# A change to a kernel

A Trainium2 kernel in Tile for eight cores. Each change is traced through the code before it is run; then its result is given, and at the end why.

## The inputs

From the reference program:

~~~python
kernel_name = 'mk_sandwich_d1_jaxref_r4_2e5e98'
~~~

The reference program's inputs, by name, type and shape, before any split over the cores:

~~~text
L0_attn_hidden: bfloat16 [8, 512, 256]
L0_attn_norm1_w: bfloat16 [256]
L0_attn_norm2_w: bfloat16 [256]
L0_attn_g_wq: bfloat16 [256, 256]
L0_attn_g_kv_down: bfloat16 [256, 64]
L0_attn_g_k_up: bfloat16 [64, 64]
L0_attn_g_v_up: bfloat16 [64, 64]
L0_attn_g_wo: bfloat16 [256, 256]
L0_attn_l_wq: bfloat16 [256, 256]
L0_attn_l_wk: bfloat16 [256, 64]
L0_attn_l_wv: bfloat16 [256, 64]
L0_attn_l_wo: bfloat16 [256, 256]
L0_ffn_gate_w: bfloat16 [256, 8]
L0_ffn_w1: bfloat16 [8, 256, 1024]
L0_ffn_w2: bfloat16 [8, 1024, 256]
L0_ffn_w3: bfloat16 [8, 256, 1024]
~~~

## The kernel

This version passes the check below. Parts that the changes do not touch are left out, as marked.

~~~python
from contextlib import ExitStack
import numpy as np
import ml_dtypes
from concourse import mybir
import concourse.bass as bass
from concourse.replica_groups import (
    PhysicalAddress,
    get_dma_mask_from_physical,
    logical_to_physical_core_id,
)
F = mybir.dt.float32
R = mybir.dt.float32r
B = mybir.dt.bfloat16
ALU = mybir.AluOpType
ACT = mybir.ActivationFunctionType
AX = mybir.AxisListType
CORES = ("core_a", "core_b", "hbm")
def input_shard_spec():
    return {"L0_attn_hidden": (CORES, None, None)}
def _consts():
    r = np.arange(128)
    f = np.zeros((128, 512), np.float32)
# ... lines 23 to 30 left out
    for li, base in enumerate((1e6, 1e4)):
# ... lines 32 to 35 left out
        for d in range(16):
            tab[d] = c[d // 2]
            tab[16 + d] = -s[d // 2] if d % 2 == 0 else s[d // 2]
        tabs[:, 512 * li : 512 * li + 512] = np.tile(tab, (4, 1))
    k = np.arange(128)[:, None]
    q = np.arange(192)[None, :]
    m = np.zeros((128, 1002), np.float32)
    m[:, 1000] = np.arange(128) + 1
# ... lines 44 to 46 left out
    m[:, 704:832] = np.eye(128)
    m[:, 832:992] = np.arange(1, 161)[None]
    m[:, 992:1000] = np.arange(8)[None]
    m[:, 320:448] = ((q >= k) & (q - k < 64))[:, :128]
    m[:, 0:128] = (q[:, :128] >= k)
    m[:, 128:320] = (q >= k) & (q - k < 64)
    return f, sel, tabs, m.astype(ml_dtypes.bfloat16)
def kernel(tc, ins, outs):
# ... lines 55 to 60 left out
    I = {k[3:]: v for k, v in ins.items()}
    G, V, S, T = nc.gpsimd, nc.vector, nc.scalar, nc.tensor
    with ExitStack() as es:
        P = es.enter_context(tc.sbuf_pool(name="sb", bufs=1))
        pid = nc.sync.partition_id()
        D = es.enter_context(tc.tile_pool(name="dr", bufs=1, space=bass.MemoryType.DRAM))
        NCH = 2
        CW = 4 // NCH
        every = D.tile([NCH, 8, 128 * CW, 256], B, name="every", addr_space="Local")
        cc = es.enter_context(tc.collective(replica_groups=[list(range(8))], shared_outs=[every[:]], sems=NCH))
        x = P.tile([128, 4, 256], B, name="x")
        mk = P.tile([128, 1002], B, name="mk")
        w1 = P.tile([128, 8, 2, 1024], B, name="w1")
        w3 = P.tile([128, 8, 2, 1024], B, name="w3")
        w2 = P.tile([128, 8, 8, 256], B, name="w2")
        gw_b = P.tile([128, 2, 8], B, name="gw_b")
        bias = P.tile([128, 4], F, name="bias")
        tmp4 = P.tile([128, 4], F, name="tmp4")
        tmp4b = P.tile([128, 4], F, name="tmp4b")
        h = P.tile([128, 4, 256], F, name="h")
        xn = P.tile([128, 4, 256], F, name="xn")
        xsb = P.tile([128, 4, 256], B, name="xsb")
        posm = P.tile([128, 4, 8], F, name="posm")
        pg = P.tile([128, 2, 4, 8], B, name="pg")
        iop = P.tile([128, 2], F, name="iop")
        scr = D.tile([8, 2, 512], B, name="scr", addr_space="Local")
        yo = P.tile([128, 4, 256], B, name="yo")
        fl = P.tile([128, 8], F, name="fl")
        good = P.tile([128, 8], F, name="good")
        flag = P.tile([1, 1], mybir.dt.int32, name="flag")
        V.memset(bias[:, 0:1], 1e-5)
        V.memset(bias[:, 1:2], 1e-6)
        V.memset(bias[:, 2:3], -4.0)
        V.memset(bias[:, 3:4], 1e-11)
        V.memset(fl[:], 0.0)
        def attention(safe):
            with ExitStack() as ph:
                attention_body(safe, ph)
        def attention_body(safe, ph):
            sfx = "r" if safe else ""
            Q = ph.enter_context(tc.sbuf_pool(name="at" + sfx, bufs=1))
            Q2 = ph.enter_context(tc.sbuf_pool(name="at2" + sfx, bufs=2))
            PS = ph.enter_context(tc.psum_pool(name="ps" + sfx, bufs=1))
            big = lambda: PS.tile([128, 2, 512], F, name="big", tag="big", bufs=2)
            side = {}
            def side_pool(name):
                if side:
                    side["cm"].__exit__(None, None, None)
                side["cm"] = tc.psum_pool(name=name + sfx, bufs=1, reuse_waits="tile")
                side["pool"] = side["cm"].__enter__()
            side_pool("ac0")
            ph.callback(lambda: side["cm"].__exit__(None, None, None))
            acc = lambda: side["pool"].tile([128, 512], F, name="acc", tag="acc", bufs=2)
            third = lambda: side["pool"].tile([128, 2, 512], F, name="third", tag="third", bufs=1)
            ndt = lambda: PS.tile([128, 512], F, name="nd", tag="nd", bufs=2)
            wm = Q.tile([128, 128], B, name="wm")
            V.memset(wm[:], 0.5)
            identF = Q.tile([128, 128], F, name="identF")
            ib0 = Q.tile([128, 128], B, name="ib0")
# ... lines 120 to 123 left out
            xv = I["attn_hidden"][0].rearrange("(t p) d -> p t d", p=128)
            if not safe:
                nc.sync.dma_start(out=x[:, 0:2], in_=xv[:, 0:2])
                S.dma_start(out=x[:, 2:4], in_=xv[:, 2:4])
            kvd_b = Q.tile([128, 2, 64], B, name="kvd_b")
            nc.sync.dma_start(out=kvd_b[:], in_=I["attn_g_kv_down"][:, :].rearrange("(k p) n -> p k n", p=128))
            wq_b = Q.tile([128, 2, 2, 256], B, name="wq_b")
            S.dma_start(out=wq_b[:, 0], in_=I["attn_g_wq"][:, :].rearrange("(k p) n -> p k n", p=128))
            nw = Q.tile([128, 2, 2], B, name="nw")
            nc.sync.dma_start(out=nw[:, 0, :], in_=I["attn_norm1_w"][:].rearrange("(k p) -> p k", p=128))
            up_b = Q.tile([64, 2, 64], B, name="up_b")
            nc.sync.dma_start(out=up_b[:, 0, :], in_=I["attn_g_k_up"][:, :])
            nc.sync.dma_start(out=up_b[:, 1, :], in_=I["attn_g_v_up"][:, :])
            cs = Q.tile([128, 384], R, name="cs")
            G.dma_start(out=cs[:], in_=cf_d[:, 128:512])
            tabs = Q.tile([128, 2, 512], F, name="tabs")
            S.dma_start(out=tabs[:, 0], in_=ctab_d[:, 0:512])
            sel = Q.tile([32, 5, 128], R, name="sel")
# ... lines 142 to 145 left out
            wo_b = Q.tile([128, 2, 2, 256], B, name="wo_b")
# ... lines 147 to 151 left out
            lkv_b = Q.tile([128, 2, 2, 64], B, name="lkv_b")
# ... lines 153 to 163 left out
            nwf = Q.tile([128, 2, 2], F, name="nwf")
            wqc = Q.tile([128, 2, 4, 2, 128], R, name="wqc")
            kupv = Q.tile([64, 256], R, name="kupv")
            kvdT = Q.tile([64, 256], R, name="kvdT")
            wkv = Q.tile([128, 2, 256], R, name="wkv")
            wkc = Q.tile([128, 2, 128], R, name="wkc")
            wv = Q.tile([128, 2, 64], R, name="wv")
            wo = Q.tile([128, 2, 2, 256], R, name="wo")
            vp = Q.tile([128, 2, 4, 4, 48], B, name="vp")
            onp = Q.tile([128, 48], B, name="onp")
# ... lines 174 to 176 left out
            G.tensor_copy(kupv[:, 192:256], vp[0:64, 0, 0, 0:2, 0:32])
            def warm(n, where=acc):
                if not safe:
                    ps = where()
                    for _ in range(n):
                        T.matmul(ps[:], wm[:], wm[:].unsqueeze(1).to_broadcast([128, 4, 128]), start=True, stop=True)
            def rotcols(dst, src):
                d = dst.rearrange("p a n (h c) -> p a n h c", h=2)
                G.tensor_copy(d[:, :, :, 0], src)
                dr = d[:, :, :, 1].rearrange("p a n (i two) -> p a n i two", two=2)
                sr = src.rearrange("p a n (i two) -> p a n i two", two=2)
                for w in range(2):
                    G.tensor_copy(dr[:, :, :, :, w], sr[:, :, :, :, 1 - w])
            def wq_build(li):
                rotcols(
                    wqc[:, li].rearrange("p t k (g c) -> p t (k g) c", g=4),
                    wq_b[:, li].rearrange("p k (g t d) -> p t (k g) d", g=4, t=4),
                )
            def v4(ap):
                return ap.rearrange("p (a g c) -> p a g c", a=1, g=4)
            epsI = Q.tile([128, 128], R, name="epsI")
# ... lines 198 to 202 left out
            mv = Q.tile([128, 4, 2], F, name="ln0_mv")
            nm = Q.tile([128, 4], F, name="nm")
            eb = Q.tile([128, 4], F, name="eb")
            ebr = Q.tile([128, 4, 128], R, name="ebr")
            rv = Q.tile([128, 4], F, name="rv")
            rstd = Q.tile([128, 4], F, name="rstd0")
            def pair_stats(out, ins):
                sts = [Q2.tile([128, V.BN_STATS_DIM], F, name="bnst%d" % i, tag="bnst%d" % i) for i in range(len(ins))]
                for st, a in zip(sts, ins):
                    V.bn_stats(out=st[:], in_=a)
                for st, o in zip(sts, out):
                    V.bn_aggr(out=o, in_=st[:])
# ... lines 215 to 224 left out
            def late_setup():
                rsq(rstd[:], mv[:, :, 1], bias[:, 0:1], tmp4[:])
                for t in range(4):
                    G.tensor_scalar(h[:, t], xn[:, t], rstd[:, t : t + 1], None, ALU.mult)
            onerow = am = None
            if safe:
                onerow = Q.tile([128, 128], R, name="onerow")
                am = Q.tile([128, 3, 128], F, name="am")
# ... lines 233 to 239 left out
            def row_maxima(li, qcr, t):
                cols = Q.tile([128, 4, 128], F, name="mxc", tag="mxc")
                V.memset(cols[:], 0.0)
                for i in range(4):
                    for g in range(4):
# ... lines 245 to 249 left out
                        sm = Q2.tile([128, 512], F, name="sm", tag="sm", bufs=1)
# ... lines 251 to 259 left out
                negmax = Q.tile([128, 512], R, name="negmax", tag="negmax")
                V.tensor_scalar(negmax[:], pt[:], -1.0, None, ALU.mult)
                return negmax
            EXP = dict(func=ACT.Exp, bias=0.0 if safe else bias[:, 2:3], scale=0.25)
            def fold_kv():
                pk = fold[:, 0]
                for kt in range(2):
                    T.matmul(pk[0:64, 128 * kt : 128 * kt + 128], kvd_b[:, kt], ib0[:], start=True, stop=True)
                S.activation(out=kvdT[:], in_=pk[0:64, 0:256], func=ACT.Copy)
            def fold_kv2():
                pw = fold[:, 1]
                for kt in range(2):
                    T.matmul(pw[:, 256 * kt : 256 * kt + 256], kvdT[:, 128 * kt : 128 * kt + 128], kupv[:], start=True, stop=True)
                S.activation(out=wkv[:].rearrange("p k c -> p (k c)"), in_=pw, func=ACT.Copy)
            def xt_half(li, xt, src, half):
                one = li == 1 and half == 0
                pa = acc() if half == 0 else ndt()
# ... lines 277 to 287 left out
            def layer(li, xt, h, tail):
                tab = tabs[:, li]
                qcr = Q.tile([128, 5, 512], R, name="qc", tag="qc")
# ... lines 291 to 296 left out
                def qproj(t):
                    for kt in range(2):
                        T.matmul(qb[t], wqc[:, li, t, kt], xt[:, kt], start=kt == 0, stop=kt == 1)
                def square(t):
                    sq = Q2.tile([128, 512], R, name="sq", tag="sq", bufs=3)
                    S.activation(out=sq[:], in_=kb[:] if t == 4 else qb[t], func=ACT.Square)
                    return sq
                def epssq(dst):
                    for u in range(4):
                        T.matmul(dst[:, 128 * u : 128 * u + 128], ebr[:, u], epsI[:], start=u == 0, stop=False, skip_group_check=True)
                def meansq(dst, t, sq, last):
                    off = 128 - 4 * t
                    T.matmul(dst, zsum[:, off : off + 128], sq[:], start=False, stop=last, skip_group_check=True)
                def rsqrt_rows(ss, nm):
                    rt = Q.tile([32, 512], F, name="rt" + nm)
                    rs = Q.tile([32, 512], R, name="rs" + nm)
                    S.activation(out=rt[:], in_=ss[0:32], func=ACT.Ln, bias=bias[0:32, 1:2])
                    S.activation(out=rs[:], in_=rt[:], func=ACT.Exp, scale=-0.5)
                    return rs
                def bcast(t, rs):
                    bc = acc()
                    T.matmul(bc[:], sel[0:20, t], rs[0:20], start=True, stop=True)
                    return bc
                def rope(t):
                    V.tensor_mul(qcr[:, t], qb[t], tab)
# ... lines 322 to 325 left out
                kc = Q2.tile([128, 512], R, name="kc", bufs=1)
# ... lines 327 to 365 left out
                at = Q.tile([128, 2, 512], R, name="at", tag="at")
                wid = (512, 384, 256, 128) if li == 0 else (192, 192, 192, 128)
                segs = ((0,), (1,), (2, 3)) if li == 0 else ((0, 1), (2, 3))
                NS = len(segs)
                nd = {}
                negmax = {}
                def score(t, si, blk, pt, buf):
                    js = segs[si]
                    if safe and si == 0 and blk == 0:
                        negmax[t] = row_maxima(li, qcr, t)
                    sc = buf()
                    o = 0
                    for j in js:
                        for b in range(2):
                            r = slice(64 * blk + 32 * b, 64 * blk + 32 * b + 32)
                            T.matmul(sc[:, b, o : o + wid[j]], qcr[r, 4, 128 * j : 128 * j + 128], qcr[r, t, 128 * j : 128 * j + wid[j]], start=True, stop=not safe)
                            if safe:
                                T.matmul(sc[:, b, o : o + wid[j]], onerow[r, :], negmax[t][r, 128 * j : 128 * j + wid[j]], start=False, stop=True)
                        o += wid[j]
                    S.activation(out=pt[:, 2 * blk : 2 * blk + 2, 0:o], in_=sc[:, :, 0:o], **EXP)
                def mask(si, pt):
                    js = segs[si]
                    if li == 0 and len(js) == 1:
                        pm, m = pt[:, :, 0:128], mk[:, 0:128].unsqueeze(1).to_broadcast([128, 4, 128])
                    elif li == 0:
                        pm = pt[:].rearrange("p g (u c) -> p g u c", u=2)[:, :, :, 0:128]
                        m = mk[:, 0:128].unsqueeze(1).unsqueeze(1).to_broadcast([128, 4, 2, 128])
                    elif si == 0:
                        pm = pt[:].rearrange("p g (u c) -> p g u c", u=2)
                        m = mk[:, 128:320].unsqueeze(1).unsqueeze(1).to_broadcast([128, 4, 2, 192])
                    else:
                        pm, m = pt[:, :, 0:320], mk[:, 128:448].unsqueeze(1).to_broadcast([128, 4, 320])
                    V.tensor_mul(pm, pm, m)
                def pv(t, si, pt, i):
                    pr, tt = t // 2, t % 2
                    if (tt, si, i) == (0, 0, 0):
                        nd[pr] = (ndt(), ndt())
                    lo = 16 if tt == 0 else 0
                    o = 0
                    for j in segs[si]:
                        q0, w = 128 * j, wid[j]
                        for g in range(4):
                            lhs = vp[:, li, j, g, lo : lo + 32] if i == 1 else onp[:, lo : lo + 32]
                            T.matmul(nd[pr][i][32 * g : 32 * g + 32, q0 : q0 + w], lhs, pt[:, g, o : o + w], start=(tt, j) == (0, 0), stop=(tt, j) == (1, 3), skip_group_check=True)
                        o += w
                lds = [Q2.tile([128, 512], F, name="ld", tag="ld", bufs=2) for _ in range(2)]
                def guard(pr):
                    if not safe:
                        V.tensor_reduce(out=fl[:, 2 * li + pr : 2 * li + pr + 1], in_=lds[pr][:], axis=AX.X, op=ALU.max, apply_absolute_value=True)
                def finish(pr, c0, c1, part=3):
                    den, num = nd[pr]
                    ld = lds[pr]
                    c = slice(c0, c1)
                    if part & 1:
                        nd["rec"] = rec = Q2.tile([128, 512], F, name="rec", bufs=1)
                        S.activation(out=ld[:, c], in_=den[:, c], func=ACT.Ln)
                        S.activation(out=rec[:, c], in_=ld[:, c], func=ACT.Exp, scale=-1.0)
                    rec = nd["rec"]
                    if part == 3:
                        V.tensor_mul(at[:, pr, c], num[:, c], rec[:, c])
                    elif part == 1:
                        V.tensor_copy(at[:, pr, c], num[:, c])
                    else:
                        V.tensor_mul(at[:, pr, c], at[:, pr, c].bitcast(F), rec[:, c])
                LAG = 0 if safe else 2
                steps = [(t, si) for t in range(4) for si in range(NS)]
                pts = {}
                bufs = [big, big, big if safe else third]
                if not safe:
                    side_pool("th%d" % li)
                def scale(t):
                    bc = third()[:, 0] if t == 1 else ndt()[:]
                    T.matmul(bc, sel[0:20, t], rsb[0:20], start=True, stop=True)
                    V.tensor_mul(qcr[:, t], qc[:, t], bc)
                for n in range(len(steps) + LAG):
                    old = steps[n - LAG] if n >= LAG else None
                    if n < len(steps):
                        t, si = steps[n]
                        pt = pts[n] = Q2.tile([128, 4, 512 if li == 0 else 384], B, name="pt", tag="pt", bufs=2 if safe else 4)
                        for blk in range(2):
                            score(t, si, blk, pt, bufs[(2 * n + blk) % 3])
                            if n + blk == 0 and not safe:
                                rsb = rsqrt_rows(ssb, "b")
                        if n == 0 and not safe:
                            scale(1)
                        mask(si, pt)
                        if n == 0 and not safe:
                            scale(2)
                            scale(3)
                    if old:
                        pv(*old, pts[n - LAG], 0)
                        pv(*old, pts[n - LAG], 1)
                        if old == (1, NS - 1):
                            finish(0, 0, 512, 1)
                        if old == steps[2 * NS]:
                            finish(0, 0, 512, 2)
                            guard(0)
                        if old == (3, NS - 2):
                            finish(1, 0, 256)
                if not safe:
                    side_pool("ac%d" % (li + 1))
                def project(half):
                    po = acc()
                    for t2 in range(2):
                        t = 2 * half + t2
                        for pr in range(2):
                            T.matmul(po[:, 256 * t2 : 256 * t2 + 256], at[:, pr, 128 * t : 128 * t + 128], wo[:, li, pr], start=pr == 0, stop=pr == 1)
                    return po
                pos = [project(0)]
                finish(1, 256, 512)
                pos.append(project(1))
                for half in range(2):
                    sl = slice(2 * half, 2 * half + 2)
                    V.tensor_add(h[:, sl], h[:, sl], pos[half][:].rearrange("p (t d) -> p t d", t=2))
                tail(0)
                if li == 0:
                    guard(1)
                tail(1)
                return guard
            ENG = {mybir.EngineType.PE, mybir.EngineType.Activation, mybir.EngineType.DVE}
            with tc.manual_schedule(engines=ENG):
                warm(8)
                xt0 = Q.tile([128, 2, 512], R, name="xt", tag="xt")
                fold = big()
                fold_kv()
                xt_half(0, xt0, xn, 0)
                fold_kv2()
                warm(2)
                xt_half(0, xt0, xn, 1)
                warm(3)
                nxt = {}
                ss1 = Q.tile([128, 4], F, name="ss1")
                sqj = Q.tile([128, 256], B, name="sqj")
                eb1 = Q.tile([128, 4], F, name="eb1")
                def to_layer1(half):
                    if half == 0:
                        nxt["xt"] = Q.tile([128, 2, 512], R, name="xt", tag="xt")
                    xt_half(1, nxt["xt"], h, half)
                    sl = slice(2 * half, 2 * half + 2)
                    for t in range(2 * half, 2 * half + 2):
                        if half == 0:
                            S.activation(out=sqj[:], in_=h[:, t], func=ACT.Square, scale=1.0 / 16.0, accum_out=ss1[:, t : t + 1])
                        else:
                            V.scalar_tensor_tensor(sqj[:], h[:, t], 1.0 / 256.0, h[:, t], ALU.mult, ALU.mult, accum_out=ss1[:, t : t + 1])
                    G.tensor_scalar(eb1[:, sl], ss1[:, sl], 1e-6, None, ALU.add)
                    G.tensor_copy(ebr[:, sl], eb1[:, sl].unsqueeze(2).to_broadcast([128, 2, 128]))
                G.tensor_copy(nwf[:, 1], nw[:, 1])
                layer(0, xt0, h, to_layer1)
                wq_build(1)
                for kt in range(2):
                    rotcols(v4(wkc[:, kt]), v4(lkv_b[:, 0, kt]))
                G.tensor_copy(wv[:], lkv_b[:, 1])
                G.tensor_copy(wo[:, 1], wo_b[:, 1])
                lnw = {k: Q.tile([128, 4, 2] if k[:2] == "mv" else [128, 4], F, name="ln" + k) for k in ("mv1", "mv2", "r1", "r2", "n1", "n2", "t1", "t2")}
                xm = Q.tile([128, 4, 256], F, name="xm", tag="qc")
                xsT = Q.tile([128, 2, 2, 256], R, name="xsT", tag="xt")
                gw = Q.tile([128, 2, 8], R, name="gw")
                G.tensor_copy(gw[:], gw_b[:])
                def stats_half(src, which, half):
                    mv, r, n, tm = (lnw[k + which] for k in ("mv", "r", "n", "t"))
                    sl = slice(2 * half, 2 * half + 2)
                    ts = (2 * half, 2 * half + 1)
                    pair_stats([mv[:, t, :] for t in ts], [src[:, t, :] for t in ts])
                    S.activation(out=tm[:, sl], in_=mv[:, sl, 1], func=ACT.Ln, bias=bias[:, 0:1])
                    S.activation(out=r[:, sl], in_=tm[:, sl], func=ACT.Exp, scale=-0.5)
                def shift_half(which, half):
                    mv, r, n, tm = (lnw[k + which] for k in ("mv", "r", "n", "t"))
                    sl = slice(2 * half, 2 * half + 2)
                    G.tensor_scalar(n[:, sl], mv[:, sl, 0], -1.0, None, ALU.mult)
                    G.tensor_mul(n[:, sl], n[:, sl], r[:, sl])
                    for t in range(2 * half, 2 * half + 2):
                        S.activation(out=xm[:, t], in_=x[:, t], func=ACT.Identity, bias=lnw["n1"][:, t : t + 1])
                def residual_half(half):
                    for t in range(2 * half, 2 * half + 2):
                        V.scalar_tensor_tensor(h[:, t], h[:, t], lnw["r1"][:, t : t + 1], xm[:, t], ALU.mult, ALU.add)
                def norm_half(half):
                    for t in range(2 * half, 2 * half + 2):
                        V.tensor_scalar(xn[:, t], h[:, t], lnw["mv2"][:, t, 0:1], lnw["r2"][:, t : t + 1], ALU.subtract, ALU.mult)
                        G.tensor_copy(xsb[:, t], xn[:, t])
                def trans_half(half):
                    ps = acc()
                    for kt in range(2):
                        for t in range(2):
                            T.transpose(ps[:, 256 * kt + 128 * t : 256 * kt + 128 * t + 128], xn[:, 2 * half + t, 128 * kt : 128 * kt + 128], ident)
                    S.activation(out=xsT[:, half], in_=ps[:].rearrange("p (k c) -> p k c", k=2), func=ACT.Copy)
                def half_done(half):
                    stats_half(h, "1", half)
                    shift_half("1", half)
                G.tensor_copy(iop[:], mk[:, 1000:1002])
                guard1 = layer(1, nxt["xt"], h, half_done)
                residual_half(0)
                stats_half(h, "2", 0)
                residual_half(1)
                stats_half(h, "2", 1)
                norm_half(0)
                trans_half(0)
                norm_half(1)
                trans_half(1)
                pl = acc()
                for t in range(4):
                    for kt in range(2):
                        T.matmul(pl[:, 8 * t : 8 * t + 8], xsT[:, t // 2, kt, 128 * (t % 2) : 128 * (t % 2) + 128], gw[:, kt], start=kt == 0, stop=kt == 1)
                mx = Q.tile([128, 4, 8], F, name="mx")
                mi = Q.tile([128, 4, 8], mybir.dt.uint32, name="mi")
                lg = Q.tile([128, 4, 8], F, name="lg")
                guard1(1)
                V.tensor_copy(lg[:], pl[:, 0:32].rearrange("p (t e) -> p t e", t=4))
                for t in range(4):
                    V.max(out=mx[:, t], in_=lg[:, t])
                for t in range(4):
                    V.max_index(out=mi[:, t], in_max=mx[:, t], in_values=lg[:, t])
                mif = Q.tile([128, 4, 2], F, name="mif")
                V.tensor_copy(mif[:], mi[:, :, 0:2])
                iota8 = mk[:, 992:1000].unsqueeze(1).to_broadcast([128, 4, 8])
                oh1 = Q.tile([128, 4, 8], F, name="oh1")
                oh2 = Q.tile([128, 4, 8], F, name="oh2")
                V.tensor_tensor(oh1[:], iota8, mif[:, :, 0:1].to_broadcast([128, 4, 8]), ALU.is_equal)
                V.tensor_tensor(oh2[:], iota8, mif[:, :, 1:2].to_broadcast([128, 4, 8]), ALU.is_equal)
                selb = Q.tile([128, 4, 8], B, name="selb")
                V.tensor_add(selb[:], oh1[:], oh2[:])
                pp = acc()
                T.matmul(pp[:, 0:32], mk[:, 448:576], selb[:].rearrange("p t e -> p (t e)"), start=True, stop=False, skip_group_check=True)
                for u in range(3):
                    T.matmul(pp[:, 8 * u + 8 : 32].rearrange("p (t e) -> p t e", e=8), mk[:, 576:704], selb[:, u : u + 1].to_broadcast([128, 3 - u, 8]), start=False, stop=u == 2, skip_group_check=True)
                dl = Q.tile([128, 4, 1], F, name="dl")
                V.tensor_sub(dl[:], mx[:, :, 1:2], mx[:, :, 0:1])
                S.activation(out=dl[:], in_=dl[:], func=ACT.Exp)
                V.scalar_tensor_tensor(posm[:], pp[:, 0:32].rearrange("p (t e) -> p t e", t=4), 1.0, selb[:], ALU.add, ALU.mult)
                g1 = Q.tile([128, 4, 1], F, name="g1")
                G.tensor_scalar(g1[:], dl[:], 1.0, None, ALU.add)
                V.reciprocal(g1[:], g1[:])
                G.tensor_mul(dl[:], dl[:], g1[:])
                G.tensor_mul(oh1[:], oh1[:], g1[:].to_broadcast([128, 4, 8]))
                G.tensor_mul(oh2[:], oh2[:], dl[:].to_broadcast([128, 4, 8]))
                G.tensor_add(pg[:, 1], oh1[:], oh2[:])
        def rsq(out, in_, beps, tmp, scale=1.0):
            S.activation(out=tmp, in_=in_, func=ACT.Ln, bias=beps, scale=scale)
            S.activation(out=out, in_=tmp, func=ACT.Exp, scale=-0.5)
        def raise_flag(W2, PA):
            V.tensor_reduce(out=fl[:, 4:5], in_=posm[:], axis=AX.XY, op=ALU.max)
            V.tensor_scalar(good[:, 0:4], fl[:, 0:4], 20.0, None, ALU.is_le)
            V.tensor_scalar(good[:, 4:5], fl[:, 4:5], 160.5, None, ALU.is_le)
            one = W2.tile([128, 1], F, name="one", bufs=1)
            V.memset(one[:], 1.0)
            ps = PA.tile([128, 257], F, name="yp", tag="m", bufs=2)
            T.matmul(ps[0:1, 0:5], one[:], good[:, 0:5], start=True, stop=True)
            fs = W2.tile([1, 1], F, name="fs", bufs=1)
            V.tensor_reduce(out=fs[:], in_=ps[0:1, 0:5], axis=AX.X, op=ALU.add)
            V.tensor_copy(flag[:], fs[:])
        def experts(safe):
            with ExitStack() as xs:
                experts_body(safe, xs)
        def experts_body(safe, xs):
            sfx = "r" if safe else ""
            W2 = xs.enter_context(tc.sbuf_pool(name="wk" + sfx, bufs=2, reuse_waits="tile"))
            PA = xs.enter_context(tc.psum_pool(name="pa" + sfx, bufs=1))
            oacc = [PA.tile([128, 2, 256], F, name="oacc%d" % i) for i in range(2)]
            CAP = 160
            ib = mk[:, 704:832]
            def combine(ct, yb, first, last):
                for t in range(4):
                    T.matmul(oacc[t // 2][:, t % 2], ct[:, 128 * t : 128 * t + 128], yb[:], start=first and t % 2 == 0, stop=last, skip_group_check=True)
            def window():
                xgs, hts, cts = {}, {}, {}
                rows = W2.tile([128, 8, 2, 512], B, name="rows", bufs=1)
                rowq = W2.tile([128, 2, 2, 512], B, name="rowq", bufs=1)
                def gather(e):
                    oh = W2.tile([128, 4, CAP], B, name="oh", tag="oh", bufs=3)
                    for t in range(4):
                        V.tensor_scalar(oh[:, t], mk[:, 832:992], posm[:, t, e : e + 1], None, ALU.is_equal)
                    xg = PA.tile([128, 2, CAP], F, name="xg", tag="m", bufs=2)
                    for kt in range(2):
                        for t in range(4):
                            T.matmul(xg[:, kt], xsb[:, t, 128 * kt : 128 * kt + 128], oh[:, t], start=t == 0, stop=t == 3)
                    xgs[e] = W2.tile([128, 2, CAP], B, name="xgb", tag="xgb", bufs=3)
                    S.activation(out=xgs[e][:], in_=xg[:], func=ACT.Copy)
                def spread():
                    G.tensor_copy(pg[:, 0], posm[:])
                    tp = PA.tile([64, 128], B, name="tp", tag="m", bufs=2)
                    T.transpose(tp[:], pg[:].rearrange("p w t e -> p (w t e)"), ib)
                    tps = W2.tile([64, 128], B, name="tps", bufs=1)
                    S.activation(out=tps[:], in_=tp[:], func=ACT.Copy)
                    for w in range(2):
                        nc.sync.dma_start(out=scr[:, w].rearrange("e (t c) -> t e c", t=4), in_=tps[32 * w : 32 * w + 32, :])
                    for e0, e1 in ((0, 1), (1, 4)):
                        nc.sync.dma_start(out=rows[:, e0:e1], in_=scr[e0:e1].rearrange("(a e) w c -> a e w c", a=1).to_broadcast([128, e1 - e0, 2, 512]))
                    for k in range(4):
                        nc.sync.dma_start(
                            out=rowq[32 * k : 32 * k + 32].rearrange("p q w c -> p q (w c)"),
                            in_=scr[:].rearrange("(a q k) w c -> k a q (w c)", a=1, k=4)[k].to_broadcast([32, 2, 1024]),
                        )
                    nc.sync.dma_start(out=rows[:, 4:8], in_=scr[4:8].rearrange("(a e) w c -> a e w c", a=1).to_broadcast([128, 4, 2, 512]))
                def up(e):
                    hT = hts[e] = W2.tile([128, 8, CAP], B, name="hT", tag="hT", bufs=8)
                    for f0 in (0, 3, 6):
                        nf = min(3, 8 - f0)
                        pa = PA.tile([128, 3, CAP], F, name="pa", tag="pa", bufs=2)
                        pb = PA.tile([128, 3, CAP], F, name="pb", tag="pb", bufs=2)
                        for dst, w in ((pa, w1), (pb, w3)):
                            for f in range(nf):
                                for kt in range(2):
                                    c0 = 128 * (f0 + f)
                                    T.matmul(dst[:, f], w[:, e, kt, c0 : c0 + 128], xgs[e][:, kt], start=kt == 0, stop=kt == 1)
                        sa = W2.tile([128, 3, CAP], B, name="sa")
                        S.activation(out=sa[:, 0:nf], in_=pa[:, 0:nf], func=ACT.Silu)
                        V.tensor_mul(hT[:, f0 : f0 + nf], sa[:, 0:nf], pb[:, 0:nf])
                def gated(row, col):
                    ct = W2.tile([128, 512], B, name="ct", tag="ct", bufs=3)
                    V.scalar_tensor_tensor(ct[:], row[:, 0], iop[:, col : col + 1], row[:, 1], ALU.is_equal, ALU.mult)
                    return ct
                def down(e):
                    ct = gated(rows[:, e], 0)
                    yp = PA.tile([128, 256], F, name="yp", tag="m", bufs=2)
                    for f in range(8):
                        T.matmul(yp[:], hts[e][:, f, 0:128], w2[:, e, f], start=f == 0, stop=f == 7)
                    yb = W2.tile([128, 256], B, name="yb")
                    S.activation(out=yb[:], in_=yp[:], func=ACT.Copy)
                    return ct, yb
                def down_rest(q):
                    ct = gated(rowq[:, q], 1)
                    yp = PA.tile([128, 256], F, name="yp", tag="m", bufs=2)
                    for f in range(8):
                        for k in range(4):
                            T.matmul(yp[32 * k : 32 * k + 32, :], hts[4 * q + k][:, f, 128:160], w2[:, 4 * q + k, f], start=f == 0, stop=f == 7, skip_group_check=True)
                    yb = W2.tile([128, 256], B, name="yb")
                    S.activation(out=yb[:], in_=yp[:], func=ACT.Copy)
                    return ct, yb
                gather(0)
                spread()
                gather(1)
                up(0)
                todo = []
                for e in range(8):
# ... lines 699 to 704 left out
                    if todo:
                        combine(*todo.pop(0), e == 1 and not safe, False)
                    todo.append(down(e))
                    if e == 2 and not safe:
                        raise_flag(W2, PA)
                    if e in (4, 7):
                        todo.append(down_rest(e // 5))
                while todo:
                    a = todo.pop(0)
                    combine(*a, False, not todo and not safe)
            tc.keep_in_program_order(S.preload_act_table_set("silu_and_others"))
            if not safe:
                with tc.manual_schedule(engines={mybir.EngineType.PE}):
                    window()
            else:
                zt = W2.tile([128, 512], B, name="zt", bufs=1)
                V.memset(zt[:], 0.0)
                for i in range(2):
                    T.matmul(oacc[i][:].rearrange("p t d -> p (t d)"), zt[:, 0:128], zt[:], start=True, stop=False, skip_group_check=True)
                with tc.For_i(0, 4):
                    window()
                    V.tensor_scalar(posm[:], posm[:], -float(CAP), None, ALU.add)
            mv3 = W2.tile([128, 4, 2], F, name="mv3")
            rs3 = W2.tile([128, 4], F, name="rs3")
            nm3 = W2.tile([128, 4], F, name="nm3")
            for c in range(2):
                sl = slice(2 * c, 2 * c + 2)
                for t in range(2 * c, 2 * c + 2):
                    st = W2.tile([128, V.BN_STATS_DIM], F, name="bnst")
                    V.bn_stats(out=st[:], in_=oacc[t // 2][:, t % 2])
                    V.bn_aggr(out=mv3[:, t, :], in_=st[:])
                rsq(rs3[:, sl], mv3[:, sl, 1], bias[:, 0:1], tmp4[:, sl])
            tc.no_sync_barrier()
            for c in range(2):
                sl = slice(2 * c, 2 * c + 2)
                V.scalar_tensor_tensor(nm3[:, sl], mv3[:, sl, 0], -1.0, rs3[:, sl], ALU.mult, ALU.mult)
                for t in range(2 * c, 2 * c + 2):
                    S.activation(out=xn[:, t], in_=oacc[t // 2][:, t % 2], func=ACT.Identity, scale=rs3[:, t : t + 1], bias=nm3[:, t : t + 1])
                    V.tensor_add(yo[:, t], xn[:, t], h[:, t])
        attention(False)
        experts(False)
# ... lines 746 to 749 left out
        for arm in tc.SwitchCoreId([mybir.EngineType.Pool]):
# ... lines 751 to 754 left out
            if r:
                for c in range(NCH):
# ... lines 757 to 763 left out
                    )
            else:
                cc.wait_entry_barrier(synchronizes=[every[:]])
                n = sum(
# ... lines 768 to 778 left out
~~~

## The check

Each version is built for the chip and then run in the instruction-level simulator with its race detector on. The run must end, and the outputs must be finite and agree with the reference within bounds. A version can fail by a data race, a semaphore race, a deadlock, NaN or inf, wrong values, a read of memory that it has not written, or a refusal by the build. The simulator fills memory that was never written with NaN and refuses most reads of bytes that still belong to an earlier tile. Tile gives a tile its slot at its first write; tiles of one tag take their slots in the order in which the code first writes them, while other ready work may be reordered; a deadlock over slots is found when the kernel is built.

## Change 1, to the kernel above

~~~diff
--- before.py
+++ after.py
@@ -85,6 +85,10 @@
         iop = P.tile([128, 2], F, name="iop")
         scr = D.tile([8, 2, 512], B, name="scr", addr_space="Local")
         yo = P.tile([128, 4, 256], B, name="yo")
+        oh1 = P.tile([128, 4, 8], F, name="oh1")
+        oh2 = P.tile([128, 4, 8], F, name="oh2")
+        dl = P.tile([128, 4, 1], F, name="dl")
+        g1 = P.tile([128, 4, 1], F, name="g1")
         fl = P.tile([128, 8], F, name="fl")
         good = P.tile([128, 8], F, name="good")
         flag = P.tile([1, 1], mybir.dt.int32, name="flag")
@@ -457,11 +461,13 @@
                         pv(*old, pts[n - LAG], 1)
                         if old == (1, NS - 1):
                             finish(0, 0, 512, 1)
-                        if old == steps[2 * NS]:
+                        if li == 0 and old == steps[2 * NS]:
                             finish(0, 0, 512, 2)
                             guard(0)
                         if old == (3, NS - 2):
                             finish(1, 0, 256)
+                            if li == 1:
+                                finish(0, 0, 512, 2)
                 if not safe:
                     side_pool("ac%d" % (li + 1))
                 def project(half):
@@ -474,9 +480,17 @@
                 pos = [project(0)]
                 finish(1, 256, 512)
                 pos.append(project(1))
+                if li == 1:
+                    warm(9, ndt)
                 for half in range(2):
                     sl = slice(2 * half, 2 * half + 2)
-                    V.tensor_add(h[:, sl], h[:, sl], pos[half][:].rearrange("p (t d) -> p t d", t=2))
+                    if li == 0:
+                        V.tensor_add(h[:, sl], h[:, sl], pos[half][:].rearrange("p (t d) -> p t d", t=2))
+                    else:
+                        for t2 in range(2):
+                            t = 2 * half + t2
+                            V.scalar_tensor_tensor(h[:, t], pos[half][:, 256 * t2 : 256 * t2 + 256], 1.0, h[:, t], ALU.mult, ALU.add, accum_out=lnw["s1"][:, t : t + 1])
+                            S.activation(out=sqj[:], in_=h[:, t], func=ACT.Square, scale=1.0 / 16.0, accum_out=lnw["q1"][:, t : t + 1])
                 tail(0)
                 if li == 0:
                     guard(1)
@@ -516,31 +530,34 @@
                     rotcols(v4(wkc[:, kt]), v4(lkv_b[:, 0, kt]))
                 G.tensor_copy(wv[:], lkv_b[:, 1])
                 G.tensor_copy(wo[:, 1], wo_b[:, 1])
-                lnw = {k: Q.tile([128, 4, 2] if k[:2] == "mv" else [128, 4], F, name="ln" + k) for k in ("mv1", "mv2", "r1", "r2", "n1", "n2", "t1", "t2")}
-                xm = Q.tile([128, 4, 256], F, name="xm", tag="qc")
+                lnw = {k: Q.tile([128, 4, 2] if k[:2] == "mv" else [128, 4], F, name="ln" + k) for k in ("mv2", "s1", "q1", "r1", "r2", "n1", "n2", "t1", "t2")}
                 xsT = Q.tile([128, 2, 2, 256], R, name="xsT", tag="xt")
                 gw = Q.tile([128, 2, 8], R, name="gw")
                 G.tensor_copy(gw[:], gw_b[:])
-                def stats_half(src, which, half):
-                    mv, r, n, tm = (lnw[k + which] for k in ("mv", "r", "n", "t"))
+                def rstd_half(which, var, half):
                     sl = slice(2 * half, 2 * half + 2)
-                    ts = (2 * half, 2 * half + 1)
-                    pair_stats([mv[:, t, :] for t in ts], [src[:, t, :] for t in ts])
-                    S.activation(out=tm[:, sl], in_=mv[:, sl, 1], func=ACT.Ln, bias=bias[:, 0:1])
-                    S.activation(out=r[:, sl], in_=tm[:, sl], func=ACT.Exp, scale=-0.5)
-                def shift_half(which, half):
-                    mv, r, n, tm = (lnw[k + which] for k in ("mv", "r", "n", "t"))
+                    S.activation(out=lnw["t" + which][:, sl], in_=var, func=ACT.Ln, bias=bias[:, 0:1])
+                    S.activation(out=lnw["r" + which][:, sl], in_=lnw["t" + which][:, sl], func=ACT.Exp, scale=-0.5)
+                def var_half(half):
                     sl = slice(2 * half, 2 * half + 2)
-                    G.tensor_scalar(n[:, sl], mv[:, sl, 0], -1.0, None, ALU.mult)
-                    G.tensor_mul(n[:, sl], n[:, sl], r[:, sl])
-                    for t in range(2 * half, 2 * half + 2):
-                        S.activation(out=xm[:, t], in_=x[:, t], func=ACT.Identity, bias=lnw["n1"][:, t : t + 1])
+                    V.scalar_tensor_tensor(lnw["t1"][:, sl], lnw["s1"][:, sl], -1.0 / 65536.0, lnw["s1"][:, sl], ALU.mult, ALU.mult)
+                    V.tensor_add(lnw["t1"][:, sl], lnw["t1"][:, sl], lnw["q1"][:, sl])
+                    rstd_half("1", lnw["t1"][:, sl], half)
+                    G.tensor_scalar(lnw["n1"][:, sl], lnw["s1"][:, sl], -1.0 / 256.0, None, ALU.mult)
+                    G.tensor_mul(lnw["n1"][:, sl], lnw["n1"][:, sl], lnw["r1"][:, sl])
                 def residual_half(half):
                     for t in range(2 * half, 2 * half + 2):
-                        V.scalar_tensor_tensor(h[:, t], h[:, t], lnw["r1"][:, t : t + 1], xm[:, t], ALU.mult, ALU.add)
+                        V.scalar_tensor_tensor(h[:, t], h[:, t], lnw["r1"][:, t : t + 1], x[:, t], ALU.mult, ALU.add)
+                def stats_half(half):
+                    ts = (2 * half, 2 * half + 1)
+                    pair_stats([lnw["mv2"][:, t, :] for t in ts], [h[:, t, :] for t in ts])
+                    rstd_half("2", lnw["mv2"][:, ts[0] : ts[1] + 1, 1], half)
                 def norm_half(half):
-                    for t in range(2 * half, 2 * half + 2):
-                        V.tensor_scalar(xn[:, t], h[:, t], lnw["mv2"][:, t, 0:1], lnw["r2"][:, t : t + 1], ALU.subtract, ALU.mult)
+                    t0, t1 = 2 * half, 2 * half + 1
+                    V.scalar_tensor_tensor(lnw["n2"][:, t1 : t1 + 1], lnw["mv2"][:, t1, 0:1], -1.0, lnw["r2"][:, t1 : t1 + 1], ALU.mult, ALU.mult)
+                    S.activation(out=xn[:, t1], in_=h[:, t1], func=ACT.Identity, scale=lnw["r2"][:, t1 : t1 + 1], bias=lnw["n2"][:, t1 : t1 + 1])
+                    V.tensor_scalar(xn[:, t0], h[:, t0], lnw["mv2"][:, t0, 0:1], lnw["r2"][:, t0 : t0 + 1], ALU.subtract, ALU.mult)
+                    for t in (t0, t1):
                         G.tensor_copy(xsb[:, t], xn[:, t])
                 def trans_half(half):
                     ps = acc()
@@ -548,15 +565,12 @@
                         for t in range(2):
                             T.transpose(ps[:, 256 * kt + 128 * t : 256 * kt + 128 * t + 128], xn[:, 2 * half + t, 128 * kt : 128 * kt + 128], ident)
                     S.activation(out=xsT[:, half], in_=ps[:].rearrange("p (k c) -> p k c", k=2), func=ACT.Copy)
-                def half_done(half):
-                    stats_half(h, "1", half)
-                    shift_half("1", half)
                 G.tensor_copy(iop[:], mk[:, 1000:1002])
-                guard1 = layer(1, nxt["xt"], h, half_done)
+                guards = layer(1, nxt["xt"], h, var_half)
                 residual_half(0)
-                stats_half(h, "2", 0)
+                stats_half(0)
                 residual_half(1)
-                stats_half(h, "2", 1)
+                stats_half(1)
                 norm_half(0)
                 trans_half(0)
                 norm_half(1)
@@ -567,9 +581,10 @@
                         T.matmul(pl[:, 8 * t : 8 * t + 8], xsT[:, t // 2, kt, 128 * (t % 2) : 128 * (t % 2) + 128], gw[:, kt], start=kt == 0, stop=kt == 1)
                 mx = Q.tile([128, 4, 8], F, name="mx")
                 mi = Q.tile([128, 4, 8], mybir.dt.uint32, name="mi")
-                lg = Q.tile([128, 4, 8], F, name="lg")
-                guard1(1)
-                V.tensor_copy(lg[:], pl[:, 0:32].rearrange("p (t e) -> p t e", t=4))
+                lg = pl[:, 0:32].rearrange("p (t e) -> p t e", t=4)
+                warm(4)
+                guards(0)
+                guards(1)
                 for t in range(4):
                     V.max(out=mx[:, t], in_=lg[:, t])
                 for t in range(4):
@@ -577,8 +592,6 @@
                 mif = Q.tile([128, 4, 2], F, name="mif")
                 V.tensor_copy(mif[:], mi[:, :, 0:2])
                 iota8 = mk[:, 992:1000].unsqueeze(1).to_broadcast([128, 4, 8])
-                oh1 = Q.tile([128, 4, 8], F, name="oh1")
-                oh2 = Q.tile([128, 4, 8], F, name="oh2")
                 V.tensor_tensor(oh1[:], iota8, mif[:, :, 0:1].to_broadcast([128, 4, 8]), ALU.is_equal)
                 V.tensor_tensor(oh2[:], iota8, mif[:, :, 1:2].to_broadcast([128, 4, 8]), ALU.is_equal)
                 selb = Q.tile([128, 4, 8], B, name="selb")
@@ -587,20 +600,21 @@
                 T.matmul(pp[:, 0:32], mk[:, 448:576], selb[:].rearrange("p t e -> p (t e)"), start=True, stop=False, skip_group_check=True)
                 for u in range(3):
                     T.matmul(pp[:, 8 * u + 8 : 32].rearrange("p (t e) -> p t e", e=8), mk[:, 576:704], selb[:, u : u + 1].to_broadcast([128, 3 - u, 8]), start=False, stop=u == 2, skip_group_check=True)
-                dl = Q.tile([128, 4, 1], F, name="dl")
                 V.tensor_sub(dl[:], mx[:, :, 1:2], mx[:, :, 0:1])
                 S.activation(out=dl[:], in_=dl[:], func=ACT.Exp)
                 V.scalar_tensor_tensor(posm[:], pp[:, 0:32].rearrange("p (t e) -> p t e", t=4), 1.0, selb[:], ALU.add, ALU.mult)
-                g1 = Q.tile([128, 4, 1], F, name="g1")
-                G.tensor_scalar(g1[:], dl[:], 1.0, None, ALU.add)
-                V.reciprocal(g1[:], g1[:])
-                G.tensor_mul(dl[:], dl[:], g1[:])
-                G.tensor_mul(oh1[:], oh1[:], g1[:].to_broadcast([128, 4, 8]))
-                G.tensor_mul(oh2[:], oh2[:], dl[:].to_broadcast([128, 4, 8]))
-                G.tensor_add(pg[:, 1], oh1[:], oh2[:])
+                for t in range(4):
+                    G.tensor_scalar(h[:, t], h[:, t], lnw["n1"][:, t : t + 1], None, ALU.add)
         def rsq(out, in_, beps, tmp, scale=1.0):
             S.activation(out=tmp, in_=in_, func=ACT.Ln, bias=beps, scale=scale)
             S.activation(out=out, in_=tmp, func=ACT.Exp, scale=-0.5)
+        def gates():
+            G.tensor_scalar(g1[:], dl[:], 1.0, None, ALU.add)
+            V.reciprocal(g1[:], g1[:])
+            G.tensor_mul(dl[:], dl[:], g1[:])
+            G.tensor_mul(oh1[:], oh1[:], g1[:].to_broadcast([128, 4, 8]))
+            G.tensor_mul(oh2[:], oh2[:], dl[:].to_broadcast([128, 4, 8]))
+            G.tensor_add(pg[:, 1], oh1[:], oh2[:])
         def raise_flag(W2, PA):
             V.tensor_reduce(out=fl[:, 4:5], in_=posm[:], axis=AX.XY, op=ALU.max)
             V.tensor_scalar(good[:, 0:4], fl[:, 0:4], 20.0, None, ALU.is_le)
@@ -691,6 +705,8 @@
                     S.activation(out=yb[:], in_=yp[:], func=ACT.Copy)
                     return ct, yb
                 gather(0)
+                if not safe:
+                    gates()
                 spread()
                 gather(1)
                 up(0)
@@ -717,6 +733,7 @@
                 with tc.manual_schedule(engines={mybir.EngineType.PE}):
                     window()
             else:
+                gates()
                 zt = W2.tile([128, 512], B, name="zt", bufs=1)
                 V.memset(zt[:], 0.0)
                 for i in range(2):
~~~

### Trace

**Step 1. The hunks, in order.**
- a: `oh1`, `oh2`, `dl`, `g1` move from pool `Q` to pool `P`.
- b: for `li == 1`, `finish(0, 0, 512, 2)` moves from `old == steps[2 * NS]` to after `finish(1, 0, 256)`. It touches `at`, `rec` and `nd`; `guard(0)` leaves the layer.
- c: `warm(9, ndt)` is added after `project(1)` (PSUM tag `nd`).
- d: the layer-1 residual add becomes `scalar_tensor_tensor` with `accum_out=lnw["s1"]`, plus a Square into `q1` (via `sqj`).
- e: `lnw` drops `mv1` and gains `s1`, `q1`; `xm` goes; variance and residual helpers are rewritten.
- f: `norm_half` splits its two tokens over two engines.
- g: `half_done` gives way to `var_half`; `lg` becomes a view of PSUM `pl`; `warm(4)`, `guards(0)`, `guards(1)` are added.
- h: the gate arithmetic moves into `gates()`, called in `window` or before the safe loop; `h` gets `n1` at the end of attention.

**Step 2. Hunk a, with h.** Who writes the four tiles before `gates()` reads them? `oh1`, `oh2` are written by the two `is_equal` instructions and `dl` by `tensor_sub` and the Exp, all in attention; `g1` is first written inside `gates()`. As `P` outlives `Q`, they survive the closing of the attention pools. The growth is 320 bytes per partition in `P`. `spread()` reads `pg[:, 1]`; the fast path has `gates()` just before `spread()`, and the safe path has it before the loop, once. Running it once matters because it multiplies `oh1` in place, and `attention` rewrites its inputs on each call. This closes.

**Step 3. Hunk b, the order of the trips.** For `li == 1`, `segs = ((0, 1), (2, 3))`, so `NS = 2` and `steps` is (0,0), (0,1), (1,0), (1,1), (2,0), (2,1), (3,0), (3,1). With `LAG = 2`, `old` is:
- n = 5: (1,1), so `finish(0, 0, 512, 1)`;
- n = 6: (2,0), formerly `finish(0, 0, 512, 2)`, now nothing;
- n = 8: (3,0), so `finish(1, 0, 256)`, then the moved `finish(0, 0, 512, 2)`;
- n = 9: (3,1), nothing.

After the loop comes `finish(1, 256, 512)`.

**Step 4. Which `rec` does each call use?** The function holds it in one dictionary entry, not one per pair:
`nd["rec"] = rec = Q2.tile([128, 512], F, name="rec", bufs=1)` under `if part & 1`, then `rec = nd["rec"]`.

At n = 5, part 1 makes tile rec-A, writes columns 0:512 with `S.activation(out=rec[:, c], ...)`, and stores it. At that point `at[:, 0]` receives the unnormalised numerator.

At n = 8, `finish(1, 0, 256)` has the default `part=3`, and 3 & 1 is 1. It makes rec-B, overwrites `nd["rec"]` with it, and writes only `rec[:, 0:256]`, from `ld[:, 0:256]` of pair 1.

Then `finish(0, 0, 512, 2)` has 2 & 1 = 0. No tile is made, so `rec = nd["rec"]` is rec-B. The line that runs is
`V.tensor_mul(at[:, pr, c], at[:, pr, c].bitcast(F), rec[:, c])` with `c = slice(0, 512)`.

**Step 5. What do rec-B's columns hold?** Columns 0:256 hold the reciprocals of pair 1's denominators, where pair 0's are wanted. Columns 256:512 of rec-B have no writer: the later `finish(1, 256, 512)` makes a third tile, rec-C, and writes its columns 256:512 there.

Could the reuse of the slot hide this? Tag `rec` has `bufs=1`, so rec-B takes rec-A's bytes at its first write, and columns 256:512 physically still contain rec-A's values. Those happen to be the right reciprocals for pair 0, but they belong to an earlier tile, and the check refuses such a read. If it did not, columns 0:256 of `at[:, 0]` would still be normalised by the wrong pair.

**Step 6. Is there an earlier stop at this place, such as a slot cycle?** rec-A's accesses are now only its own write by the Exp, as no reader names it any more. rec-B can therefore take the slot after that write, rec-C after rec-B's two reads, which precede it in program order. No cycle arises. In the old order at n = 6 the entry was still rec-A, so the passing version read fully written bytes. Layer 0 keeps that order through `if li == 0 and ...`: its `steps[2 * NS]` is (2,0), before (3,1). The fault is in layer 1 alone, on every schedule.

**Step 7. Hunk c.** Does `warm(9, ndt)` steal a live accumulator? Pair 1 holds both `nd` slots, last read by `finish(1, 256, 512)`, which is written before `warm`. The matmuls of `project(1)` already need that result, so the PE can wait there without a cycle. Closed.

**Step 8. Hunks d and e.** Is `lnw` bound when the layer closure reads it? It is assigned before `layer(1, ...)`, and `li == 0` does not touch it. `s1` and `q1` are written per `t` before `var_half`, called by `tail`, reads them. The two-tensor add has `pos` as its only PSUM input, so the rule in the Trainium skill's PSUM page, at most one PSUM tensor input for a VectorE instruction, is kept. The arithmetic holds: `q1` is the mean of squares because 1/16 squared is 1/256, and `s1` squared over 65536 is the squared mean.

Dropping the shift before the second norm costs nothing: `n1` is constant along a token's row, so mean subtraction removes it, and `G.tensor_scalar(h[:, t], h[:, t], lnw["n1"]...)` restores it to `h` before the final add to `yo`.

**Step 9. Hunks f and g.** `n2` for `t1` is written just before the Identity that reads it; `t0` does not need it. For `acc` with two slots: the two `trans_half` tiles, then `pl`, `warm(4)`, and `pp`. `pp` could take `pl`'s slot only after the `max_index` reads, and the matmuls into `pp` need `selb`, which follows those reads anyway. `V.max_index` reads `lg` in PSUM and `mx` in SBUF, one PSUM tensor. `guards(0)` reads layer 1's `lds[0]`, fully written at n = 5, with no third `ld` tile made in that layer. The unprinted parts of `score` and `xt_half` do not bear on `rec`.

**Step 10. Weighing.** One fault stands: the moved `finish(0, 0, 512, 2)` takes rec-B, half of which was never written under that tile. The first such read, in layer 1 of the fast attention, covers columns 256:512 that still belong to rec-A. Wrong values in columns 0:256 of `at[:, 0]` come from the same instruction, but could show only at the output comparison. The expected failure is a refused read of another tile's data.

Verdict before the run: it reads memory that it has not written, or goes out of bounds (chance of passing: 3 in 100).

### Result

The version read memory that it had not written, or went out of bounds.

~~~text
concourse.bass_interp.WorkerFailure: Worker process crashed during simulation: 1 (exit code 1), 2 (exit code 1), 3 (exit code 1), 4 (exit code 1), 5 (exit code 1), 6 (exit code 1), 7 (exit code 1), 8 (exit code 1)
Worker 1 raised RuntimeError: Attempt to read data for sbuf tensor rec_1078 (id: 130) accessed memory that's potentially conflicting with
- rec_996 (line 424, id: 127)
~~~

## Trying a fix

Step 5 found it: rec_1078 is rec-B, written only in columns 0:256, and rec_996 is rec-A in the same single slot. Pair 0's part 2 must read rec-A before finish(1, 0, 256) replaces the dictionary entry. Swapping the two calls needs no second buffer.

~~~diff
--- before.py
+++ after.py
@@ -466,7 +466,7 @@
                             guard(0)
                         if old == (3, NS - 2):
-                            finish(1, 0, 256)
                             if li == 1:
                                 finish(0, 0, 512, 2)
+                            finish(1, 0, 256)
                 if not safe:
                     side_pool("ac%d" % (li + 1))
~~~

At n = 8 part 2 reads rec-A, whose columns 0:512 were all written at n = 5; only then does rec-B take the slot. The Exp into rec-B waits for that multiply, which needs nothing later, so one buffer suffices and no space is added. Layer 0 keeps its order. What remains is a second fault behind the first, in the sums through accum_out, the PSUM view lg or the move of gates(), all of which the trace found sound. Chance of passing: 88 in 100.

The patched version passed the check.

The run confirms that reading pair 0's reciprocals before pair 1's tile takes the slot ends the refused read; the patched version was not run on a chip. It cures the fault. It gives up part of the move: the Exp into pair 1's first `rec` tile now waits for pair 0's multiply. Separate entries and slots per pair in `finish` could keep the change's order. No run tested the other hunks alone.

## Why change 1 failed

The rule comes from the check's statement: most reads of bytes that still belong to an earlier tile are refused. Before the change, part 2 ran at `steps[2 * NS]`, before pair 1 made its tile, so the single entry `nd["rec"]` and the single slot still held pair 0's reciprocals.

By the code, a chip would go wrong too (not run): columns 0:256 of `at[:, 0]` would be multiplied by pair 1's reciprocals, whatever the stale columns hold.

The trace in hindsight. The forecast was right. Step 4 decided it, following `rec = nd["rec"]` to the second tile, and step 5 found columns 256:512 unwritten under it. Recounted: `old` is (1,1), (2,0), (3,0), (3,1) at n = 5, 6, 8, 9; in the failing version rec-A has no reader left and rec-B has two reads; the scales 1/256 and 1/65536 in step 8 hold. Two slips of wording decide nothing: step 1 speaks of two tokens in `norm_half`, where each `t` is a tile of 128 tokens, and step 9 speaks of unprinted parts of `score`, which is printed whole. The simulation was reached, so the build found no slot cycle, as step 6 said. The patched version keeps the other hunks of change 1 and still runs part 2 at (3,0), but ahead of `finish(1, 0, 256)`. Its pass agrees with steps 2 and 7 to 9 for what the simulator ran. Nothing deciding rested on the left-out lines.

To carry over. When a call that fetches a tile through a shared dictionary entry is moved past another call that replaces the entry, list which tile it now gets and whether that tile's writes cover every column it reads.
